# Weight quantisation to ternary shared between ScalarE and VectorE: scale-and-round on ScalarE, one clip on VectorE, with new semaphores and a reordered round loop on both engines

A Trainium2 kernel in raw Bass, reviewed for correctness before it was run.

## The reference

~~~python
import numpy as np
import jax
import jax.numpy as jnp
def _softmax(x, axis=-1):
    return jax.nn.softmax(x, axis=axis)
def _gelu(x):
    return jax.nn.gelu(x, approximate=True)
def _silu(x):
    return jax.nn.silu(x)
def _sigmoid(x):
    return jax.nn.sigmoid(x)
def _layernorm(x, axis=-1, eps=1e-05):
    m = jnp.mean(x, axis=axis, keepdims=True)
    v = jnp.var(x, axis=axis, keepdims=True)
    return (x - m) / jnp.sqrt(v + eps)
def _scatter_add(tgt, idx, src, axis=0):
    return tgt.at[idx].add(src)
def _segment_sum(src, seg, n):
    return jax.ops.segment_sum(src, seg, n)
kernel_name = 'mk_flamingo_gated_d1_seqx_r4_d77ec5'
def setup_inputs(seed: int=0):
    np.random.seed(seed)
    _w = jnp.asarray
    def _rec_inputs():
        import jax
        import jax.numpy as jnp
        _rk = jax.random.key(seed)
        x = -0.000125 + 0.9999 * jax.random.normal(jax.random.fold_in(_rk, 1), (4, 512, 512), jnp.float32)
        _lenS = 512 - jax.random.randint(jax.random.fold_in(_rk, 7), (4,), 0, max(1, 512 // 4) + 1, jnp.int32)
        _lenS2 = 512 - jax.random.randint(jax.random.fold_in(_rk, 8), (4,), 0, max(1, 512 // 4) + 1, jnp.int32)
        itok_BxS_13_99985 = jax.random.randint(jax.random.fold_in(_rk, 11), (4, 512), 13, 99986, jnp.int32)
        _ctx_2048P = jax.random.normal(jax.random.fold_in(_rk, 12), (4, 16, 512), jnp.float32)
        _ctx_2048c = jax.random.dirichlet(jax.random.fold_in(_rk, 512), 0.3 * jnp.ones((16,), jnp.float32), (4, 512))
        _ctx_2048t = jnp.einsum('bsk,bkd->bsd', _ctx_2048c, _ctx_2048P)
        _ctx_2048t = _ctx_2048t * jax.lax.rsqrt(jnp.mean(jnp.square(_ctx_2048t)) + 1e-12) * 0.953939
        ctx_2048 = 6.82029e-06 + 0.0200006 * (_ctx_2048t + 0.3 * jax.random.normal(jax.random.fold_in(_rk, 612), (4, 512, 512), jnp.float32))
        _g = jax.random.normal(jax.random.fold_in(_rk, 9001), (2, 1), jnp.float32)
        _g = jnp.sign(_g) * jnp.maximum(jnp.abs(_g), 1.0) + (_g == 0) * 1.0
        g_xattn = _g[0]
        g_ffn = _g[1]
        return (x, itok_BxS_13_99985, ctx_2048, g_xattn, g_ffn)
    x, itok_BxS_13_99985, ctx_2048, g_xattn, g_ffn = _rec_inputs()
    def _L0_xattn_setup():
        import jax, jax.numpy as jnp
        import numpy as np
        B, S, D = (4, 1024, 512)
        E = 4
        F = 2048 // E
        VOCAB = 25000
        key = jax.random.key(seed)
        k1, k2, k3, k4, k5 = jax.random.split(key, 5)
        hidden_states = jax.random.normal(k1, (B, S, D), dtype=jnp.float32)
        token_ids = jax.random.randint(k2, (B, S), 0, VOCAB, dtype=jnp.int64)
        Wg = jax.random.normal(k3, (E, F, D), dtype=jnp.float32) * 0.02
        Wu = jax.random.normal(k4, (E, F, D), dtype=jnp.float32) * 0.02
        Wd = jax.random.normal(k5, (E, D, F), dtype=jnp.float32) * 0.02
        return {'hidden_states': hidden_states, 'token_ids': token_ids, 'Wg': Wg, 'Wu': Wu, 'Wd': Wd}
    _L0_xattn_all = _L0_xattn_setup()
    _L0_xattn_in = {k: v for k, v in _L0_xattn_all.items() if k in ()}
    del _L0_xattn_all
    def _L0_ffn_setup():
        import jax, jax.numpy as jnp
        import numpy as np
        ACT_BITS = 8
        EPS = 1e-05
        def act_quant(x, bits=ACT_BITS):
            qb = float(2 ** (bits - 1))
            scale = qb / jnp.clip(jnp.max(jnp.abs(x), axis=-1, keepdims=True), EPS)
            xq = jnp.clip(jnp.round(x * scale), -qb, qb - 1) / scale
            return x + jax.lax.stop_gradient(xq - x)
        def weight_quant(w):
            scale = 1.0 / jnp.clip(jnp.mean(jnp.abs(w)), EPS)
            wq = jnp.clip(jnp.round(w * scale), -1.0, 1.0) / scale
            return w + jax.lax.stop_gradient(wq - w)
        def fwht(x):
            shape = x.shape
            n = shape[-1]
            x = x.reshape(-1, n)
            h = 1
            while h < n:
                x = x.reshape(-1, n // (2 * h), 2, h)
                a, b = (x[..., 0, :], x[..., 1, :])
                x = jnp.stack([a + b, a - b], axis=-2).reshape(-1, n)
                h *= 2
            return (x * (1.0 / np.sqrt(n)).astype(np.float32)).reshape(shape)
        def bitlinear(x, w):
            return jnp.einsum('bsh,oh->bso', act_quant(x), weight_quant(w))
        def h_bitlinear(x, w):
            return jnp.einsum('bsh,oh->bso', act_quant(fwht(x)), weight_quant(w))
        key = jax.random.key(seed)
        k1, k2, k3, k4 = jax.random.split(key, 4)
        H, I = (512, 2048)
        B, S = (4, 512)
        std_in = 1.0 / np.sqrt(H)
        std_mid = 1.0 / np.sqrt(I)
        return {'x': jax.random.normal(k1, (B, S, H), dtype=jnp.float32), 'w_gate': jax.random.normal(k2, (I, H), dtype=jnp.float32) * std_in, 'w_up': jax.random.normal(k3, (I, H), dtype=jnp.float32) * std_in, 'w_down': jax.random.normal(k4, (H, I), dtype=jnp.float32) * std_mid}
    _L0_ffn_all = _L0_ffn_setup()
    _L0_ffn_in = {k: v for k, v in _L0_ffn_all.items() if k in ('w_gate', 'w_up', 'w_down')}
    del _L0_ffn_all
    return {'x': x, 'itok_BxS_13_99985': itok_BxS_13_99985, 'ctx_2048': ctx_2048, 'g_xattn': g_xattn, 'g_ffn': g_ffn, 'L0_ffn_w_gate': _L0_ffn_in['w_gate'], 'L0_ffn_w_up': _L0_ffn_in['w_up'], 'L0_ffn_w_down': _L0_ffn_in['w_down']}
def reference(x, itok_BxS_13_99985, ctx_2048, g_xattn, g_ffn, L0_ffn_w_gate, L0_ffn_w_up, L0_ffn_w_down):
    import jax
    import jax.numpy as jnp
    def _L0_xattn_ref(hidden_states, token_ids, Wg, Wu, Wd):
        import jax, jax.numpy as jnp
        import numpy as np
        B, S, D = (4, 1024, 512)
        E = 4
        F = 2048 // E
        VOCAB = 25000
        tokens_per_expert = VOCAB // E
        tid = jnp.clip(token_ids, 0, VOCAB - 1)
        expert_ids = jnp.minimum(tid // tokens_per_expert, E - 1)
        out = jnp.zeros_like(hidden_states)
        for e in range(E):
            g = jax.nn.silu(jnp.einsum('bsd,fd->bsf', hidden_states, Wg[e]))
            u = jnp.einsum('bsd,fd->bsf', hidden_states, Wu[e])
            y = jnp.einsum('bsf,df->bsd', g * u, Wd[e])
            out = jnp.where((expert_ids == e)[..., None], y, out)
        return out
    def _L0_ffn_ref(x, w_gate, w_up, w_down):
        import jax, jax.numpy as jnp
        import numpy as np
        ACT_BITS = 8
        EPS = 1e-05
        def act_quant(x, bits=ACT_BITS):
            qb = float(2 ** (bits - 1))
            scale = qb / jnp.clip(jnp.max(jnp.abs(x), axis=-1, keepdims=True), EPS)
            xq = jnp.clip(jnp.round(x * scale), -qb, qb - 1) / scale
            return x + jax.lax.stop_gradient(xq - x)
        def weight_quant(w):
            scale = 1.0 / jnp.clip(jnp.mean(jnp.abs(w)), EPS)
            wq = jnp.clip(jnp.round(w * scale), -1.0, 1.0) / scale
            return w + jax.lax.stop_gradient(wq - w)
        def fwht(x):
            shape = x.shape
            n = shape[-1]
            x = x.reshape(-1, n)
            h = 1
            while h < n:
                x = x.reshape(-1, n // (2 * h), 2, h)
                a, b = (x[..., 0, :], x[..., 1, :])
                x = jnp.stack([a + b, a - b], axis=-2).reshape(-1, n)
                h *= 2
            return (x * (1.0 / np.sqrt(n)).astype(np.float32)).reshape(shape)
        def bitlinear(x, w):
            return jnp.einsum('bsh,oh->bso', act_quant(x), weight_quant(w))
        def h_bitlinear(x, w):
            return jnp.einsum('bsh,oh->bso', act_quant(fwht(x)), weight_quant(w))
        gate = bitlinear(x, w_gate)
        up = bitlinear(x, w_up)
        intermediate = jax.nn.silu(gate) * up
        return h_bitlinear(intermediate, w_down)
    x = x + jnp.tanh(g_xattn[0]) * _L0_xattn_ref(_layernorm(x, axis=-1), itok_BxS_13_99985, ctx_2048, ctx_2048, ctx_2048)
    x = x + jnp.tanh(g_ffn[0]) * _L0_ffn_ref(_layernorm(x, axis=-1), L0_ffn_w_gate, L0_ffn_w_up, L0_ffn_w_down)
    return x
_drawn_inputs = setup_inputs
def setup_inputs(seed=0):
    import zlib
    import numpy as np
    out = dict(_drawn_inputs(seed))
    spreads = {}
    factors = {}
    for name, (base, spread) in spreads.items():
        noise = np.random.default_rng([zlib.crc32(name.encode()), seed]).standard_normal(out[name].shape)
        drawn = base * np.exp(spread * noise) if base else spread * noise
        out[name] = jnp.asarray(drawn.astype(out[name].dtype))
    for name, factor in factors.items():
        out[name] = (out[name] * factor).astype(out[name].dtype)
    return out
~~~

## The kernel before

This version passed the check below.

Parts that the change does not touch are left out, as marked.

~~~python
from contextlib import ExitStack
import concourse.bass as bass
from concourse import mybir
F32 = mybir.dt.float32
F32R = mybir.dt.float32r
BF16 = mybir.dt.bfloat16
I32 = mybir.dt.int32
ALU = mybir.AluOpType
ACT = mybir.ActivationFunctionType
AX_X = mybir.AxisListType.X
P = 128
T = 2048
D = 512
F = 2048
E = 4
NT = T // P
DC = D // P
FC = F // P
NQ = F // 512
VOCAB = 25000
PER_EXPERT = VOCAB // E
NI = NT + E - 1
N_LEAD = NT - 3
LN_EPS = 1e-5
Q_EPS = 1e-5
QB = 128.0
MAGIC = 12582912.0
HAD_SCALE = float(F) ** -0.5
C_ID, C_H, C_TRI, C_ONE, C_IOTA = 0, P, 2 * P, 3 * P, 4 * P
C_TOK, C_ROW = 5 * P, 5 * P + NT
C_PART, C_N = 5 * P + 2 * NT, 5 * P + 2 * NT + 4
def ds(i, n=1):
    return bass.ds(i, n)
class Steps:
    def __init__(self, eng, sem, base=0):
        self.eng, self.sem, self.base, self.n = eng, sem, base, 0
    def did(self, ins):
# ... lines 38 to 40 left out
    def wait(self, number=None):
        self.eng.wait_ge(self.sem, self.base + (self.n if number is None else number))
def gated_moe_bitnet_kernel(nc, x, ids, ctxt, wgate, wup, wdown, gates, consts, out):
    with ExitStack() as persistent:
        def sb(name, shape, dt, stack=persistent):
            return stack.enter_context(nc.sbuf_tensor(name, shape, dt))
        def sem(name):
            return persistent.enter_context(nc.semaphore(name))
# ... lines 49 to 58 left out
        wsum = sb("wsum", [P, 3], F32)
        wmean = sb("wmean", [P, 3], F32)
        wscale = sb("wscale", [P, 3], F32)
        gate_c = sb("gate_c", [P, 1], F32)
        up_c = sb("up_c", [P, 1], F32)
# ... lines 64 to 84 left out
        early = ExitStack()
        stage = sb("stage", [P, 4, 4 * D], F32, early)
        ct_hi = sb("ct_hi", [P, E * DC, D], F32R, early)
        ct_lo = sb("ct_lo", [P, E * DC, D], F32R, early)
# ... lines 89 to 139 left out
        yamax = sb("yamax", [P, 2], F32, late)
        yrec = sb("yrec", [P, 2], F32, late)
        yqs = sb("yqs", [P, 2], F32, late)
        yqs_minus = sb("yqs_minus", [P, 2], F32, late)
        out_s = sb("out_s", [P, NT], F32, late)
        res = sb("res", [P, 2, D], F32, late)
        late.close()
        bank = [persistent.enter_context(nc.psum_tensor(f"bank{b}", [P, 512], F32)) for b in range(8)]
        ps_xT, ps_h, ps_aT, ps_y, ps_rank, ps_order, ps_wsum = (bank[b] for b in (0, 1, 2, 3, 4, 5, 6))
        ps_y_last = bank[4]
        ps_gate, ps_up, ps_mT, ps_had, ps_yT, ps_down, ps_xqT = bank[0], (bank[1], bank[2]), *bank[3:8]
        yT_bf, xqT_bf = (b_[:, 0:D // 2].bitcast(BF16).rearrange("p (b m) -> p b m", m=P) for b_ in (ps_yT, ps_xqT))
        end_mT, end_had, end_yT, end_down = (ps_mT, ps_gate), (ps_had, ps_up[0]), (yT_bf, xqT_bf), (ps_down, ps_up[1])
        in_ids, in_small = sem("in_ids"), sem("in_small")
        in_slot = [sem(f"in_slot{c}") for c in range(4)]
        gathered = [sem(f"gathered{t}") for t in range(7)]
        dve_step, pool_step, act_step = sem("dve_step"), sem("pool_step"), sem("act_step")
        member_set, rank_done, picks_set, order_done, order_set = map(
            sem, ("member_set", "rank_done", "picks_set", "order_done", "order_set"))
        tables_set, tanh_done, id_bf_set = sem("tables_set"), sem("tanh_done"), sem("id_bf_set")
        ct_hi_set, ct_lo_set = sem("ct_hi_set"), sem("ct_lo_set")
        stats_set, rstd_set, xn_set = sem("stats_set"), sem("rstd_set"), sem("xn_set")
        xT_done, xT_hi_set, xT_lo_set = sem("xT_done"), sem("xT_hi_set"), sem("xT_lo_set")
        h_done, sil_set, act_set = sem("h_done"), sem("sil_set"), sem("act_set")
        aT_done, aT_hi_set, aT_lo_set = sem("aT_done"), sem("aT_hi_set"), sem("aT_lo_set")
        y_done, item_done = sem("y_done"), sem("item_done")
        wabs_set, wsum_done = sem("wabs_set"), sem("wsum_done")
        wclip_set, wq_set = sem("wclip_set"), sem("wq_set")
        fstats_set, frstd_set, xq_set = sem("fstats_set"), sem("frstd_set"), sem("xq_set")
        xamax_set, factors_set, xn2_set, xqs_set, xround_set = map(
            sem, ("xamax_set", "factors_set", "xn2_set", "xqs_set", "xround_set"))
        factor_c_set = sem("factor_c_set")
        top_set, xrec_set, yamax_set, yrec_set = map(sem, ("top_set", "xrec_set", "yamax_set", "yrec_set"))
        xqT_done, xqT_set = sem("xqT_done"), sem("xqT_set")
        gate_done, up_done, sg_set, prod_set = sem("gate_done"), sem("up_done"), sem("sg_set"), sem("prod_set")
        mixed_set, mT_done, mT_set = sem("mixed_set"), sem("mT_done"), sem("mT_set")
        had_done, y_set = sem("had_done"), sem("y_set")
        yqs_set, yround_set, yq_set, yq_end_set = map(
            sem, ("yqs_set", "yround_set", "yq_set", "yq_end_set"))
        yT_done, yqT_set, down_done, res_set = sem("yT_done"), sem("yqT_set"), sem("down_done"), sem("res_set")
        stored = [sem("stored0"), sem("stored1")]
        res_free = sem("res_free")
        block = persistent.enter_context(nc.Block())
        W_DRAM = (wgate, wup, wdown)
        @block.sync
        def _(sp):
            sp.dma_start(idt[:, :], ids).then_inc(in_ids, 16)
            sp.dma_start(cst[:, :], consts).then_inc(in_small, 16)
            sp.dma_start(gate_in[:, :], gates).then_inc(in_small, 16)
            for e in range(E):
                sp.dma_start(stage[:, e, :], ctxt[:, e, :]).then_inc(in_slot[e], 16)
            for w in range(3):
                for c in range(4):
                    if w == 0:
                        sp.wait_ge(ct_lo_set, c + 1)
                    else:
                        sp.wait_ge(wq_set, 4 * (w - 1) + c + 1)
                    sp.dma_start(stage[:, c, :], W_DRAM[w][:, c, :]).then_inc(in_slot[c], 16)
        @block.gpsimd
        def _(pool):
# ... lines 200 to 204 left out
            def gather(t):
                pool.indirect_dma_start(out=xs[:, t, :], out_offset=None, in_=x,
                                        in_offset=bass.IndirectOffsetOnAxis(ap=order[:, t:t + 1], axis=0),
                                        bounds_check=T - 1).then_inc(gathered[min(t, 6)], 16)
            def item_scale(k, n):
                b = k % 2
                pool.wait_ge(stats_set, k + 1)
                nc.gpsimd.tensor_scalar(item_var[:, b:b + 1], item_mv[:, b, 1:2], 1.0, LN_EPS, ALU.mult,
                                        ALU.add).then_inc(pool_step, 1)
                pool.wait_ge(pool_step, n + 1)
                nc.gpsimd.tensor_tensor(item_rstd[:, b:b + 1], item_var[:, b:b + 1], neg_half[:, :],
                                        ALU.pow).then_inc(rstd_set, 1)
                return n + 1
            for t in range(4):
                gather(t)
# ... lines 220 to 229 left out
            def ffn_scale(t, n):
                b = t % 2
                pool.wait_ge(fstats_set, t + 1)
                nc.gpsimd.tensor_scalar(ffn_var[:, b:b + 1], ffn_mv[:, b, 1:2], 1.0, LN_EPS, ALU.mult,
                                        ALU.add).then_inc(pool_step, 1)
                pool.wait_ge(pool_step, n + 1)
                nc.gpsimd.tensor_tensor(ffn_rstd[:, b:b + 1], ffn_var[:, b:b + 1], neg_half[:, :],
                                        ALU.pow).then_inc(pool_step, 1)
                pool.wait_ge(pool_step, n + 2)
                nc.gpsimd.tensor_scalar(ffn_shift[:, b:b + 1], ffn_mv[:, b, 0:1], ffn_rstd[:, b:b + 1], -1.0,
                                        ALU.mult, ALU.mult).then_inc(frstd_set, 1)
                return n + 2
            def x_int_scale(t):
                b = t % 2
# ... lines 244 to 286 left out
        def _(pe):
# ... lines 288 to 316 left out
            def up_product(k, b, first=False):
                e = expert_of(k)
                pe.wait_ge(ct_hi_set, e + 1)
                pe.wait_ge(ct_lo_set, e + 1)
                pe.wait_ge(xT_hi_set, k + 1)
# ... lines 322 to 358 left out
            def gate_up(t, b, n):
# ... lines 360 to 368 left out
                last.then_inc(gate_done, 1)
                if not (isinstance(q, int) and q < 2):
                    pe.wait_ge(prod_set, q - 1)
                for c in range(DC):
# ... lines 373 to 377 left out
            x_int_transposes(0, 0)
            pe.wait_ge(wq_set, 8)
            gate_up(0, 0, 0)
            down_product(NI - 1, ps_y_last)
# ... lines 382 to 406 left out
            def body(t, b, gu=True, had_=True, down=True, down_last=True, xt=True):
                for n in range(NQ):
# ... lines 409 to 412 left out
                    if y_quarter:
                        y_transposes(t_down, b_down, m, yT_bf)
                    if gu and not (isinstance(t, int) and t == 0 and n == 0):
                        gate_up(t, b, n)
                    if xt and n == 3:
                        x_int_transposes(t + 1, 1 - b)
                    if had_:
                        q = (t - 2) * NQ + n
                        if not (isinstance(q, int) and q == 0):
                            pe.wait_ge(y_set, q)
                        hadamard(t - 2, n, ps_had)
                    if y_quarter:
                        if m == 0 and not (isinstance(t, int) and t == 3):
                            pe.wait_ge(res_set, t - 3)
                        down_product_int(t_down, m, ps_down)
            def tail():
                A, B, C = NT - 3, NT - 2, NT - 1
# ... lines 430 to 446 left out
                for i, (t, m) in enumerate(quarters):
# ... lines 448 to 452 left out
                    down_product_int(t, m, end_down[t - B])
            pe.wait_ge(wq_set, 12)
            for t in range(4):
                body(t, t % 2, had_=t >= 2, down=t >= 3, down_last=False)
# ... lines 457 to 459 left out
                    body(t + b, b)
            for t in range(NT - 2, NT + 1):
                body(t, t % 2, gu=t < NT, xt=t < NT - 1)
            tail()
        @block.scalar
        def _(act_e):
            act_e.wait_ge(in_small, 32)
            nc.scalar.activation(tanh_g[:, :], gate_in[:, :], ACT.Tanh).then_inc(tanh_done, 1)
            nc.scalar.activation(item_var[:, :], gate_in[:, :], ACT.Silu).then_inc(act_step, 1)
            for e in range(E):
                act_e.wait_ge(in_slot[e], 16)
                nc.scalar.activation(ct_hi[:, e * DC:(e + 1) * DC, :].rearrange("p c n -> p (c n)"), stage[:, e, :],
                                     ACT.Copy).then_inc(ct_hi_set, 1)
            def x_upper(k, b):
                act_e.wait_ge(xT_done, k + 1)
                nc.scalar.activation(xT_hi[:, :], ps_xT[:, :], ACT.Copy).then_inc(xT_hi_set, 1)
            def silu_h(k, first=False):
                act_e.wait_ge(h_done, k + 1)
                nc.scalar.activation(sil, ps_h[:, :], ACT.Silu).then_inc(sil_set, 1)
            def a_upper(k):
                act_e.wait_ge(aT_done, k + 1)
                nc.scalar.activation(aT_hi[:, :], ps_aT[:, :], ACT.Copy).then_inc(aT_hi_set, 1)
            def weight_abs(w, c):
                act_e.wait_ge(in_slot[c], w * 16 + 32)
                nc.scalar.activation(wq[:, 2, c * F:(c + 1) * F], stage[:, c, :], ACT.Abs,
                                     accum_out=wabs[:, c:c + 1]).then_inc(wabs_set, 1)
            def weight_round(w, c):
                act_e.wait_ge(wclip_set, w * 4 + (c + 1))
                act_e.wait_ge(ct_hi_set, E)
                nc.scalar.activation(wq[:, ds(w), c * F:(c + 1) * F].rearrange("p a n -> p (a n)"), stage[:, c, :], ACT.Copy,
                                     bias=-MAGIC).then_inc(wq_set, 1)
            x_upper(0, 0)
            silu_h(0)
            x_upper(1, 1)
            a_upper(0)
            def ln_normalise(t, b):
                act_e.wait_ge(frstd_set, t + 1)
                act_e.wait_ge(ct_hi_set, E)
                nc.scalar.activation(xn2[:, b, :], xs[:, ds(t), :].rearrange("p a n -> p (a n)"), ACT.Identity,
                                     scale=ffn_rstd[:, b:b + 1], bias=ffn_shift[:, b:b + 1]).then_inc(xn2_set, 1)
            def ln_round(t, b):
                act_e.wait_ge(xqs_set, t + 1)
                nc.scalar.activation(xn2[:, b, :], xn2[:, b, :], ACT.Copy, bias=MAGIC,
                                     scale=xqs[:, b:b + 1]).then_inc(xround_set, 1)
            def x_int_evacuate(t, b):
                act_e.wait_ge(xqT_done, t + 1)
                nc.scalar.activation(xqT[:, b, :, :], xqT_bf[:, :, :], ACT.Copy).then_inc(xqT_set, 1)
            def round_(w, last=False):
                for i in range(6):
                    k = w * 6 + (i + 1)
                    if 1 <= i <= 2:
                        weight_abs(w, 2 * i - 1)
                    if i >= 3:
                        weight_round(w, i - 3)
                    silu_h(k)
                    if last and i == 5:
                        ln_round(0, 0)
                    if not (last and i == 5):
                        x_upper(k + 1, i % 2)
                    if i < 2:
                        weight_abs(w, 2 * i)
                    a_upper(k)
                    if last and i == 4:
                        ln_normalise(0, 0)
                if last:
                    x_int_evacuate(0, 0)
                weight_round(w, 3)
            with act_e.Fori(0, 2) as w:
                round_(w)
            round_(2, last=True)
            def y_round(b, m):
                quarter = y[:, b, 512 * m:512 * (m + 1)]
                nc.scalar.activation(quarter, quarter, ACT.Copy, bias=MAGIC,
                                     scale=yqs[:, b:b + 1]).then_inc(yround_set, 1)
            def mT_evacuate(t, n, bank_):
                q = t * NQ + n
                act_e.wait_ge(mT_done, q + 1)
                if not (isinstance(q, int) and q < 2):
                    act_e.wait_ge(had_done, q - 1)
                nc.scalar.activation(mT[:, n % 2, :, :].rearrange("p c m -> p (c m)"), bank_[:, :],
                                     ACT.Copy).then_inc(mT_set, 1)
            def yqT_evacuate(t, m, bank_):
                q = t * NQ + m
                act_e.wait_ge(yT_done, q + 1)
                if not (isinstance(q, int) and q < 2):
                    act_e.wait_ge(down_done, q - 1)
                nc.scalar.activation(yqT[:, m % 2, :, :], bank_[:, :, :], ACT.Copy, scale=-1.0,
                                     bias=QB - 1).then_inc(yqT_set, 1)
            def y_evacuate(t, b, n, bank_):
                act_e.wait_ge(had_done, t * NQ + n + 1)
                nc.scalar.activation(y[:, b, 512 * n:512 * (n + 1)], bank_[:, :], ACT.Copy).then_inc(y_set, 1)
            def y_cut(t, b, m):
                act_e.wait_ge(yround_set, t * NQ + m + 1)
                nc.scalar.activation(yq[:, b, 512 * m:512 * (m + 1)], y[:, b, 512 * m:512 * (m + 1)], ACT.Relu,
                                     scale=-1.0, bias=relu_top[:, :]).then_inc(yq_set, 1)
            def body(t, b, gu=True, had_=True, rnd=True, rnd_last=True, down=True, down_last=True, xt=True):
                for n in range(NQ):
# ... lines 557 to 564 left out
                    if gu:
                        q = t * NQ + n
                        act_e.wait_ge(gate_done, q + 1)
                        if not (isinstance(q, int) and q < 2):
                            act_e.wait_ge(prod_set, q - 1)
                        if n == 0:
                            act_e.wait_ge(factors_set, t + 1)
                        nc.scalar.activation(sg[:, n % 2, :], ps_gate[:, :], ACT.Silu,
                                             scale=gate_s[:, b:b + 1]).then_inc(sg_set, 1)
                    if rounding and n == 1:
                        act_e.wait_ge(yqs_set, t_rnd + 1)
                        y_round(b_rnd, m)
                    if rounding:
# ... lines 578 to 586 left out
            def tail():
                A, B, C = NT - 3, NT - 2, NT - 1
# ... lines 589 to 600 left out
                for t in (B, C):
                    for m in range(1 if t == B else 0, NQ):
                        yqT_evacuate(t, m, end_yT[m % 2])
            act_e.wait_ge(top_set, 1)
            for t in range(4):
                body(t, t % 2, had_=t >= 2, rnd=t >= 3, rnd_last=False, down=t >= 3, down_last=False)
            with act_e.Fori(2, NT // 2 - 1) as pair:
                for b in range(2):
                    t = pair * 2
# ... lines 610 to 612 left out
            tail()
        @block.vector
        def _(dve):
            tt, ts, stt = nc.vector.tensor_tensor, nc.vector.tensor_scalar, nc.vector.scalar_tensor_tensor
            st = Steps(dve, dve_step)
            nc.vector.memset(relu_top[:, :], MAGIC + QB - 1).then_inc(top_set, 1)
            dve.wait_ge(in_ids, 16)
            for e in range(1, E):
                st.did(ts(member[:, e, :], idt[:, :], float(PER_EXPERT * e), None, ALU.is_ge))
            st.did(nc.vector.memset(incl[:, :], 1.0))
            st.wait()
            st.did(ts(member[:, 0, :], member[:, 1, :], -1.0, 1.0, ALU.mult, ALU.add))
            for e in range(1, E - 1):
                last = tt(member[:, e, :], member[:, e, :], member[:, e + 1, :], ALU.subtract)
            last.then_inc(member_set, 1)
            def ct_lower(e):
                dve.wait_ge(ct_hi_set, e + 1)
                hi = ct_hi[:, e * DC:(e + 1) * DC, :].rearrange("p c n -> p (c n)")
                lo = ct_lo[:, e * DC:(e + 1) * DC, :].rearrange("p c n -> p (c n)")
                tt(lo, stage[:, e, :], hi.bitcast(F32), ALU.subtract).then_inc(ct_lo_set, 1)
            dve.wait_ge(in_small, 32)
            nc.vector.tensor_copy(ident_bf[:, :], ident).then_inc(id_bf_set, 1)
            st.did(nc.vector.tensor_copy(iota_bf[:, :], cst[:, C_IOTA:C_IOTA + P]))
            dve.wait_ge(rank_done, 1)
            st.did(nc.vector.tensor_copy(total[:, :], ps_order[:, 64:128]))
            st.wait()
            st.did(nc.vector.tensor_tensor_scan(excl[:, :], incl[:, :], total[:, :], 0.0, ALU.mult, ALU.add))
            st.wait()
            st.did(tt(excl[:, :], excl[:, :], total[:, :], ALU.subtract))
            st.wait()
            pl = place[:, :, :].rearrange("p e t -> p (e t)")
            st.did(tt(pl, ps_rank[:, 0:64], excl[:, :], ALU.add))
            st.wait()
            st.did(tt(pl, pl, member[:, :, :].rearrange("p e t -> p (e t)"), ALU.mult))
# ... lines 647 to 669 left out
            stt(order[:, :], order_part[:, 0, :], float(P), order_part[:, 1, :], ALU.mult,
                ALU.add).then_inc(order_set, 1)
            ct_lower(0)
            row0 = cst[:, C_ROW:C_ROW + NT]
            places = cst[:, C_TOK:C_TOK + NT]
            part = cst[:, C_PART:C_PART + 1]
            firsts = excl[:, :].rearrange("p (e t) -> p e t", e=E)[:, :, 0]
            st.did(nc.vector.tensor_copy(start[:, 0:E], firsts))
            st.did(nc.vector.memset(start[:, E:E + 1], float(T)))
            st.did(nc.vector.tensor_copy(start_i[:, :], firsts))
            st.wait()
            st.did(ts(cut_i[:, :], start_i[:, :], 7, None, ALU.logical_shift_right))
            st.did(ts(tile_e[:, :], row0, start[:, 1:2], None, ALU.is_ge))
            st.did(ts(place_e[:, :], places, start[:, 1:2], None, ALU.is_ge))
            for e in range(2, E):
                st.wait()
                st.did(stt(tile_e[:, :], row0, start[:, e:e + 1], tile_e[:, :], ALU.is_ge, ALU.add))
                st.did(stt(place_e[:, :], places, start[:, e:e + 1], place_e[:, :], ALU.is_ge, ALU.add))
            st.wait()
            st.did(tt(base_mask[:, :], place_e[:, :], tile_e[:, :], ALU.is_equal))
            st.did(ts(cut[:, :], cut_i[:, :], float(NT - 1), None, ALU.min))
            st.wait()
            st.did(ts(cut_row[:, :], cut[:, :], float(P), None, ALU.mult))
            st.wait()
            st.did(ts(cut_place[:, :], cut_row[:, :], part, None, ALU.add))
            st.wait()
            st.did(tt(cut_mask[:, :, 0], cut_place[:, 1:E], start[:, 1:E], ALU.is_ge))
# ... lines 697 to 705 left out
            L, X = N_LEAD, N_LEAD + E - 1
            st.did(ts(weight[:, 0:L], base_mask[:, 0:L], g, None, ALU.mult))
            st.did(ts(weight[:, L:X], cut_mask[:, :, 3], g, None, ALU.mult))
            st.did(ts(weight[:, X:NI], base_mask[:, L:NT], g, None, ALU.mult))
            nc_copy = nc.vector.tensor_copy
            st.did(nc_copy(exp_tab[:, 0:L], tile_e[:, 0:L]))
            st.did(nc_copy(exp_tab[:, L:X], cst[:, C_IOTA + 1:C_IOTA + E]))
# ... lines 713 to 717 left out
            def tile_of(k):
                if isinstance(k, int) and k < N_LEAD:
                    return k
                return dve.value_load(tile_tab[0:1, ds(k)], min_val=0, max_val=NT - 1)
            def rows(tau):
                return xs[:, ds(tau), :].rearrange("p a n -> p (a n)")
            def stats(k, b, s):
                tau = tile_of(k)
                s.did(nc.vector.bn_stats(item_stats[:, b, :], rows(tau)))
                s.wait()
                nc.vector.memset(spacer[:, :], 0.0)
                nc.vector.bn_aggr(item_mv[:, b, :], item_stats[:, b, :]).then_inc(stats_set, 1)
            def normalise(k, b, updates=None):
                tau = tile_of(k)
                if updates is not None:
                    dve.wait_ge(item_done, updates)
                dve.wait_ge(rstd_set, k + 1)
                dve.wait_ge(stats_set, k + 1)
                ts(xn[:, b, :], rows(tau), item_mv[:, b, 0:1], item_rstd[:, b:b + 1], ALU.subtract,
                   ALU.mult).then_inc(xn_set, 1)
            def x_lower(k, b):
                dve.wait_ge(xT_hi_set, k + 1)
                tt(xT_lo[:, :], ps_xT[:, :], xT_hi[:, :].bitcast(F32), ALU.subtract).then_inc(xT_lo_set, 1)
            def act_mul(k):
                dve.wait_ge(sil_set, k + 1)
                tt(act, ps_h[:, :], sil, ALU.mult).then_inc(act_set, 1)
            def a_lower(k):
                dve.wait_ge(aT_hi_set, k + 1)
                tt(aT_lo[:, :], ps_aT[:, :], aT_hi[:, :].bitcast(F32), ALU.subtract).then_inc(aT_lo_set, 1)
            def update(k, bank_=ps_y):
                tau = tile_of(k)
                dve.wait_ge(y_done, k + 1)
                stt(rows(tau), bank_[:, :], weight[:, ds(k)], rows(tau), ALU.mult, ALU.add).then_inc(item_done, 1)
            dve.wait_ge(gathered[0], 16)
            stats(0, 0, st)
            dve.wait_ge(gathered[1], 16)
            stats(1, 1, st)
            normalise(0, 0)
            ct_lower(1)
            x_lower(0, 0)
            ct_lower(2)
            normalise(1, 1)
            dve.wait_ge(gathered[2], 16)
            stats(2, 0, st)
            ct_lower(3)
            act_mul(0)
            x_lower(1, 1)
            normalise(2, 0)
            a_lower(0)
            def ln_stats(t, b, s):
                s.did(nc.vector.bn_stats(ffn_stats[:, b, :], rows(t)))
            def ln_aggregate(t, b, s):
                s.wait()
                nc.vector.memset(spacer[:, :], 0.0)
                nc.vector.bn_aggr(ffn_mv[:, b, :], ffn_stats[:, b, :]).then_inc(fstats_set, 1)
            def ln_max(t, b, s):
                dve.wait_ge(xn2_set, t + 1)
                return s.did(nc.vector.tensor_reduce(xmax[:, b:b + 1], xn2[:, b, :], AX_X, ALU.max,
                                                     apply_absolute_value=True))
            def ln_clip(b, s, max_step):
                s.wait(max_step)
                ts(xamax[:, b:b + 1], xmax[:, b:b + 1], Q_EPS, None, ALU.max).then_inc(xamax_set, 1)
            def ln_reciprocal(t, b):
                dve.wait_ge(xamax_set, t + 1)
                nc.vector.reciprocal(xrec[:, b:b + 1], xamax[:, b:b + 1]).then_inc(xrec_set, 1)
            def ln_quantise(t, b):
                dve.wait_ge(xround_set, t + 1)
                ts(xq[:, b, :], xn2[:, b, :], MAGIC, QB - 1, ALU.subtract, ALU.min).then_inc(xq_set, 1)
            def round_(w, s, last=False):
                for i in range(6):
                    k = w * 6 + (i + 1)
                    b = (i + 1) % 2
                    c = i - 2
                    def clip_above(c):
                        return s.did(ts(stage[:, c, :], stage[:, c, :], wscale[:, ds(w)], 1.0, ALU.mult, ALU.min))
                    if i >= 3:
                        clip_step = clip_above(c)
                    act_mul(k)
                    if last and i == 5:
                        ln_quantise(0, 0)
                    else:
                        x_lower(k + 1, 1 - b)
                    if i == 2:
                        dve.wait_ge(wsum_done, w + 1)
                        s.did(nc.vector.tensor_reduce(wsum[:, ds(w)], ps_wsum[:, 0:4], AX_X, ALU.add))
                        s.wait()
                        s.did(ts(wmean[:, ds(w)], wsum[:, ds(w)], 1.0 / (D * F), Q_EPS, ALU.mult, ALU.max))
                        s.wait()
                        s.did(nc.vector.reciprocal(wscale[:, ds(w)], wmean[:, ds(w)]))
                        s.wait()
                        clip_step = clip_above(c)
                    if i < 3:
                        dve.wait_ge(gathered[i + 3], 16)
                    if i == 3:
                        dve.wait_ge(gathered[6], 16 * (NT - 6))
                    if i > 0:
                        dve.wait_ge(item_done, k - 1)
                    if last and i == 4:
                        for t in range(2):
                            ln_stats(t, t, s)
                            ln_aggregate(t, t, s)
                    if not (last and i >= 4):
                        stats(k + 2, b, s)
                    if i >= 2:
                        s.wait(clip_step)
                        ts(stage[:, c, :], stage[:, c, :], -1.0, MAGIC, ALU.max, ALU.add).then_inc(wclip_set, 1)
                    if last and i == 5:
                        a_lower(k)
                    update(k - 1)
                    if not (last and i == 5):
                        a_lower(k)
                    if not (last and i >= 4):
                        normalise(k + 2, b, updates=k)
                    if last and i == 4:
                        step = ln_max(0, 0, s)
                        ln_clip(0, s, step)
                        ln_reciprocal(0, 0)
                    if last and i == 3:
                        s.did(ts(gate_c[:, :], wmean[:, 0:1], 1.0 / QB, None, ALU.mult))
                        s.did(ts(up_c[:, :], wmean[:, 1:2], HAD_SCALE / QB, None, ALU.mult))
                        ts(down_c[:, :], wmean[:, 2:3], tanh_g[:, 1:2], 1.0 / QB, ALU.mult,
                           ALU.mult).then_inc(factor_c_set, 1)
                dve.wait_ge(item_done, w * 6 + 6)
            base, per = st.n, 6 + 3 + 4
            with dve.Fori(0, 2) as w:
                s = Steps(dve, dve_step, w * per + base)
                round_(w, s)
                assert s.n == per
            st.n += 2 * per
            round_(2, st, last=True)
            dve.wait_ge(wq_set, 12)
            def y_max(t, b, part, quarters, s):
                first, end = quarters
                dve.wait_ge(y_set, t * NQ + end)
                return s.did(nc.vector.tensor_reduce(ymax_part[:, b, part:part + 1], y[:, b, 512 * first:512 * end],
                                                     AX_X, ALU.max, apply_absolute_value=True))
            def y_max_all(b, s, part_step, parts=2):
                s.wait(part_step)
                return s.did(nc.vector.tensor_reduce(ymax[:, b:b + 1], ymax_part[:, b, 0:parts], AX_X, ALU.max))
            def y_clip(t, b, s, max_step):
                dve.wait_ge(factors_set, t + 1)
                s.wait(max_step)
                ts(yamax[:, b:b + 1], ymax[:, b:b + 1], up_s[:, ds(t)], Q_EPS, ALU.mult, ALU.max).then_inc(yamax_set, 1)
            def y_reciprocal(t, b):
                dve.wait_ge(yamax_set, t + 1)
                nc.vector.reciprocal(yrec[:, b:b + 1], yamax[:, b:b + 1]).then_inc(yrec_set, 1)
            def multiply(t, b, n):
                dve.wait_ge(sg_set, t * NQ + (n + 1))
                dve.wait_ge(up_done, t * NQ + (n + 1))
                tt(prod[:, b, 4 * n:4 * n + 4, :].rearrange("p c m -> p (c m)"), ps_up[n % 2][:, :],
                   sg[:, n % 2, :], ALU.mult).then_inc(prod_set, 1)
            def butterfly(b, n, half):
                src = (prod[:, b, :, :], bfly[:, :, :], prod[:, b, :, :], bfly[:, :, :])[n]
                dst = (bfly[:, :, :], prod[:, b, :, :], bfly[:, :, :], mixed[:, b, :, :])[n]
                src, dst = (a.rearrange("p (g two h) m -> p g two (h m)", two=2, h=2 ** n) for a in (src, dst))
                return tt(dst[:, :, half], src[:, :, 0], src[:, :, 1], ALU.subtract if half else ALU.add)
            def finish(t, b, bank_=ps_down):
                dve.wait_ge(down_done, t * NQ + NQ)
                dve.wait_ge(res_free, t + 1)
                stt(res[:, b, :], bank_[:, :], out_s[:, ds(t)], rows(t), ALU.mult, ALU.add).then_inc(res_set, 1)
            def body(t, b, s, gu=True, bf=True, ym=True, rnd=True, fin=True, ln=True, ln2=True):
                o = 1 - b
                for n in range(NQ):
# ... lines 881 to 884 left out
                    if bf:
# ... lines 886 to 889 left out
                        if n == 3:
                            if not (isinstance(t, int) and t < 3):
                                dve.wait_ge(mT_done, (t - 3) * NQ + NQ)
                            butterfly(o, n, 0).then_inc(mixed_set, 1)
                        else:
                            s.did(butterfly(o, n, 0))
                    if rnd and n == 0 and not gu:
                        y_step = y_max(t - 3, o, 1, (2, 4), s)
                    if rnd and n == 1:
# ... lines 899 to 924 left out
            def y_integers(t, b, m):
                quarter = y[:, b, 512 * m:512 * (m + 1)]
                st.did(ts(quarter, quarter, yqs_minus[:, b:b + 1], MAGIC, ALU.mult, ALU.add))
                st.wait()
                ts(yq[:, b, 512 * m:512 * (m + 1)], quarter, MAGIC - (QB - 1), 0.0, ALU.subtract,
                   ALU.max).then_inc(yq_end_set, 1)
            def tail():
                A, B, C = NT - 3, NT - 2, NT - 1
                for t in (B, C):
# ... lines 934 to 940 left out
                    b = t % 2
                    st.did(ts(yqs_minus[:, b:b + 1], yrec[:, b:b + 1], up_s[:, t:t + 1], -QB, ALU.mult, ALU.mult))
                    st.did(ts(out_s[:, t:t + 1], yamax[:, b:b + 1], down_c[:, :], None, ALU.mult))
                    st.wait()
                    for m in range(NQ):
# ... lines 946 to 950 left out
            def flags(t):
                return dict(gu=t < NT, bf=1 <= t <= NT, ym=2 <= t < NT, rnd=3 <= t, fin=4 <= t,
                            ln=t < NT - 1, ln2=t < NT - 2)
            update(NI - 1, ps_y_last)
            dve.wait_ge(item_done, NI)
            for t in range(4):
# ... lines 957 to 984 left out
def kernel(x, itok_BxS_13_99985, ctx_2048, g_xattn, g_ffn, L0_ffn_w_gate, L0_ffn_w_up, L0_ffn_w_down):
# ... lines 986 to 993 left out
    arrays = {
# ... lines 995 to 1000 left out
        "gates_dram": np.tile(np.concatenate([np.asarray(g_xattn), np.asarray(g_ffn)]), (P, 1)),
# ... lines 1002 to 1005 left out
    aps = [nc.dram_tensor(n, a.shape, mybir.dt.from_np(a.dtype), kind="ExternalInput").ap()
           for n, a in arrays.items()]
    out = nc.dram_tensor("out_dram", (T, D), F32, kind="ExternalOutput").ap()
# ... lines 1009 to 1012 left out
~~~

## The change

The change lightens VectorE's part in the ternary weight quantisation that runs under the expert items. ScalarE now scales a staged chunk and rounds it by adding MAGIC in one activation (`weight_round`). VectorE clips it between `MAGIC - 1` and `MAGIC + 1` in one instruction (`weight_clip`), and ScalarE subtracts MAGIC into `wq` (`weight_store`). Two new semaphores, `wscale_set` and `wround_set`, carry the hand-overs, and the VectorE step count per round falls to eight.

~~~diff
--- before.py
+++ after.py
@@ -163,9 +163,9 @@
         h_done, sil_set, act_set = sem("h_done"), sem("sil_set"), sem("act_set")
         aT_done, aT_hi_set, aT_lo_set = sem("aT_done"), sem("aT_hi_set"), sem("aT_lo_set")
         y_done, item_done = sem("y_done"), sem("item_done")
         wabs_set, wsum_done = sem("wabs_set"), sem("wsum_done")
-        wclip_set, wq_set = sem("wclip_set"), sem("wq_set")
+        wscale_set, wround_set, wclip_set, wq_set = map(sem, ("wscale_set", "wround_set", "wclip_set", "wq_set"))
         fstats_set, frstd_set, xq_set = sem("fstats_set"), sem("frstd_set"), sem("xq_set")
         xamax_set, factors_set, xn2_set, xqs_set, xround_set = map(
             sem, ("xamax_set", "factors_set", "xn2_set", "xqs_set", "xround_set"))
         factor_c_set = sem("factor_c_set")
@@ -483,8 +483,13 @@
                 act_e.wait_ge(in_slot[c], w * 16 + 32)
                 nc.scalar.activation(wq[:, 2, c * F:(c + 1) * F], stage[:, c, :], ACT.Abs,
                                      accum_out=wabs[:, c:c + 1]).then_inc(wabs_set, 1)
             def weight_round(w, c):
+                act_e.wait_ge(wscale_set, w + 1)
+                act_e.wait_ge(ct_hi_set, E)
+                nc.scalar.activation(stage[:, c, :], stage[:, c, :], ACT.Copy, bias=MAGIC,
+                                     scale=wscale[:, ds(w)]).then_inc(wround_set, 1)
+            def weight_store(w, c):
                 act_e.wait_ge(wclip_set, w * 4 + (c + 1))
                 act_e.wait_ge(ct_hi_set, E)
                 nc.scalar.activation(wq[:, ds(w), c * F:(c + 1) * F].rearrange("p a n -> p (a n)"), stage[:, c, :], ACT.Copy,
                                      bias=-MAGIC).then_inc(wq_set, 1)
@@ -508,23 +513,26 @@
                 for i in range(6):
                     k = w * 6 + (i + 1)
                     if 1 <= i <= 2:
                         weight_abs(w, 2 * i - 1)
-                    if i >= 3:
-                        weight_round(w, i - 3)
                     silu_h(k)
                     if last and i == 5:
                         ln_round(0, 0)
                     if not (last and i == 5):
                         x_upper(k + 1, i % 2)
                     if i < 2:
                         weight_abs(w, 2 * i)
+                    if i >= 3:
+                        weight_store(w, i - 3)
                     a_upper(k)
+                    if 2 <= i and not (last and i == 5):
+                        weight_round(w, i - 2)
                     if last and i == 4:
                         ln_normalise(0, 0)
                 if last:
                     x_int_evacuate(0, 0)
-                weight_round(w, 3)
+                    weight_round(w, 3)
+                weight_store(w, 3)
             with act_e.Fori(0, 2) as w:
                 round_(w)
             round_(2, last=True)
             def y_round(b, m):
@@ -782,17 +790,17 @@
                 nc.vector.reciprocal(xrec[:, b:b + 1], xamax[:, b:b + 1]).then_inc(xrec_set, 1)
             def ln_quantise(t, b):
                 dve.wait_ge(xround_set, t + 1)
                 ts(xq[:, b, :], xn2[:, b, :], MAGIC, QB - 1, ALU.subtract, ALU.min).then_inc(xq_set, 1)
+            def weight_clip(w, c):
+                dve.wait_ge(wround_set, w * 4 + (c + 1))
+                ts(stage[:, c, :], stage[:, c, :], MAGIC - 1, MAGIC + 1, ALU.max, ALU.min).then_inc(wclip_set, 1)
             def round_(w, s, last=False):
                 for i in range(6):
                     k = w * 6 + (i + 1)
                     b = (i + 1) % 2
-                    c = i - 2
-                    def clip_above(c):
-                        return s.did(ts(stage[:, c, :], stage[:, c, :], wscale[:, ds(w)], 1.0, ALU.mult, ALU.min))
                     if i >= 3:
-                        clip_step = clip_above(c)
+                        weight_clip(w, i - 3)
                     act_mul(k)
                     if last and i == 5:
                         ln_quantise(0, 0)
                     else:
@@ -802,11 +810,9 @@
                         s.did(nc.vector.tensor_reduce(wsum[:, ds(w)], ps_wsum[:, 0:4], AX_X, ALU.add))
                         s.wait()
                         s.did(ts(wmean[:, ds(w)], wsum[:, ds(w)], 1.0 / (D * F), Q_EPS, ALU.mult, ALU.max))
                         s.wait()
-                        s.did(nc.vector.reciprocal(wscale[:, ds(w)], wmean[:, ds(w)]))
-                        s.wait()
-                        clip_step = clip_above(c)
+                        nc.vector.reciprocal(wscale[:, ds(w)], wmean[:, ds(w)]).then_inc(wscale_set, 1)
                     if i < 3:
                         dve.wait_ge(gathered[i + 3], 16)
                     if i == 3:
                         dve.wait_ge(gathered[6], 16 * (NT - 6))
@@ -817,18 +823,8 @@
                             ln_stats(t, t, s)
                             ln_aggregate(t, t, s)
                     if not (last and i >= 4):
                         stats(k + 2, b, s)
-                    if i >= 2:
-                        s.wait(clip_step)
-                        ts(stage[:, c, :], stage[:, c, :], -1.0, MAGIC, ALU.max, ALU.add).then_inc(wclip_set, 1)
-                    if last and i == 5:
-                        a_lower(k)
-                    update(k - 1)
-                    if not (last and i == 5):
-                        a_lower(k)
-                    if not (last and i >= 4):
-                        normalise(k + 2, b, updates=k)
                     if last and i == 4:
                         step = ln_max(0, 0, s)
                         ln_clip(0, s, step)
                         ln_reciprocal(0, 0)
@@ -836,10 +832,11 @@
                         s.did(ts(gate_c[:, :], wmean[:, 0:1], 1.0 / QB, None, ALU.mult))
                         s.did(ts(up_c[:, :], wmean[:, 1:2], HAD_SCALE / QB, None, ALU.mult))
                         ts(down_c[:, :], wmean[:, 2:3], tanh_g[:, 1:2], 1.0 / QB, ALU.mult,
                            ALU.mult).then_inc(factor_c_set, 1)
+                weight_clip(w, 3)
                 dve.wait_ge(item_done, w * 6 + 6)
-            base, per = st.n, 6 + 3 + 4
+            base, per = st.n, 6 + 2
             with dve.Fori(0, 2) as w:
                 s = Steps(dve, dve_step, w * per + base)
                 round_(w, s)
                 assert s.n == per
~~~

## The check

The check is the build for the chip, then a run in the instruction-level simulator with its race detector on. The run must end, and the outputs must be finite and agree with the reference within bounds. The ways it can end:

A. it passes
B. a data race: two accesses to the same memory (SBUF, PSUM or DRAM) that nothing orders, a PSUM bank conflict among them
C. a semaphore race: a wait that different increments can meet, or an increment or clear that is not ordered with a wait and can change what the wait sees
D. deadlock or hang: instructions wait on each other for ever, whether the build finds the cycle, the simulator stops, or the run times out
E. NaN or inf turns up in an output or on the way
F. wrong values: finite, but they differ from the reference by more than the check allows
G. a read of memory that was never written or still holds another tile's data, or an access out of bounds
H. the build refuses the kernel: no space, an operand or instruction that the hardware rules do not allow, or a check of the builder such as low-precision accumulation
I. the chip stops the program with an error

## The review, before the run

The new quantisation chain comes first.

**wscale.** VectorE's `reciprocal(...)` now does `.then_inc(wscale_set, 1)` once per round. `weight_round` waits for `w + 1`. Safe.

**stage[c].**
- The DMA fill is ordered by `in_slot[c]` through `weight_abs`.
- `weight_round` rewrites the chunk in place. For every c this comes after all four abs reads, by the chain `wabs_set`, PE, `wsum_done`, `wscale_set`.
- `weight_clip` waits for `wround_set` at `w * 4 + (c + 1)`, and `weight_store` waits for `wclip_set` at the same count.
- For w = 1 and 2, SP refills a slot only after `wq_set`.
- Each of the three semaphores rises by four per round: ScalarE rounds c = 0..3 at i = 2..5 (c = 3 after the loop in the last round), and clips and stores run c = 0..2 at i = 3..5 plus c = 3 at the end.

Safe.

**Step count.** Six `stats` steps plus `wsum` and `wmean` give 8, which matches `per = 6 + 2`. The build assert holds, and `st.n += 2 * per` stays consistent.

**Numerics.** Scaling, adding MAGIC and clipping at MAGIC ± 1 gives the same ternary values as clipping before rounding. An `ACT.Copy` with a pointer scale and a MAGIC bias is already used by `ln_round`. Two more semaphores add little to the total.

**The VectorE round body deserves the least trust.** The hunk at old line 817 deletes ten lines, and only three of them are the old clip. The others are `a_lower(k)` in both positions, `update(k - 1)`, and `normalise(k + 2, b, updates=k)`. No later hunk puts them back: the next one adds only `weight_clip(w, 3)`. After `stats(k + 2, b, s)` the body goes straight to `if last and i == 4:`.

What is left outside the loop:
- `normalise` for items 0, 1 and 2, so `xn_set` stops at 3.
- `a_lower(0)`, so `aT_lo_set` stops at 1.
- `update(NI - 1, ps_y_last)` after all rounds. It is the only remaining increment of `item_done`, which therefore stays at 0 during the rounds.

Trace of w = 0:
- **i = 0, k = 1.** `act_mul(1)` and `x_lower(2, 0)` can run, because item 2 was normalised in the prologue. `stats(3, 1, s)` runs and Pool can produce `rstd_set` = 4. Nothing normalises item 3, lowers item 1's activations or adds item 0 to `xs`.
- **i = 1, k = 2.** `x_lower(3, 0)` waits for `xT_hi_set` at 4. That needs `x_upper(3)`, which waits for `xT_done` at 4. That needs PE to transpose a normalised item 3, and its `xn_set` increment never comes.
- Even without that wait, a later one in the same trip is `dve.wait_ge(item_done, k - 1)`, which is `item_done >= 1`. It would be met by `update(0)`, which VectorE no longer issues.

The other engines stop behind this. PE lacks `xn_set` 4 and `aT_lo_set` 2. ScalarE sits in `x_upper(3)`. Pool lacks `stats_set` 5. SP waits for `wq_set` 1, which comes only after the `wscale` stage at i = 2. No queue can advance, so the new quantisation chain is never reached.

**Could a race be reported earlier?** Up to the stall the instructions are those of the version that passed, minus some VectorE work. In the one completed body (i = 0), `stats(3, 1)` reuses `item_mv[:, 1]` after the prologue's `normalise(1, 1)`, as before. The `sil`, `ps_h`, `ps_xT` and `xT_hi` hand-overs keep their semaphores. The consumers of the deleted work wait rather than read early, so wrong values or NaN cannot reach an output before the stall.

**Could the build refuse it?** `c`, `clip_above` and `clip_step` were removed together with their uses, and the assert holds. The operand forms are ones already in the kernel, but for the register offset in ScalarE's `scale=wscale[:, ds(w)]`.

Chances: A 1%, B 2%, C 1%, D 93%, E 0%, F 1%, G 1%, H 1%, I 0%.
Forecast: D

## The result

The version deadlocked.

~~~text
DeadlockException: Deadlock detected!
simulate(): machine quiescent with 33 timeline(s) still parked — deadlock:
  core 0 I-154: parked on SemWait { wait: SyncWait { sync_type: semaphore, id: 126, ant_name: Some("stats_set"), wait_mode: sem_ge_imm, wait_value: Some(5), wait_reg: None }, receive_overhead_ns: 35 }
  core 0 I-156: parked on DeviceAcquire { device: Engine { engine: Pool, component: WAIT_STAGE }, role: OTHER, parts: DeviceParts { mask: 65535, mode: 0 } }
  core 0 I-158: parked on DeviceAcquire { device: Engine { engine: Pool, component: WAIT_STAGE }, role: OTHER, parts: DeviceParts { mask: 65535, mode: 0 } }
  core 0 I-160: parked on DeviceAcquire { device: Engine { engine: Pool, component: WAIT_STAGE }, role: OTHER, parts: DeviceParts { mask: 65535, mode: 0 } }
  core 0 I-162: parked on DeviceAcquire { device: Engine { engine: Pool, component: WAIT_STAGE }, role: OTHER, parts: DeviceParts { mask: 65535, mode: 0 } }
  core 0 I-164: parked on DeviceAcquire { device: Engine { engine: Pool, component: WAIT_STAGE }, role: OTHER, parts: DeviceParts { mask: 65535, mode: 0 } }
  core 0 I-166: parked on DeviceAcquire { device: Engine { engine: Pool, component: WAIT_STAGE }, role: OTHER, parts: DeviceParts { mask: 65535, mode: 0 } }
  core 0 I-168: parked on DeviceAcquire { device: Engine { engine: Pool, component: WAIT_STAGE }, role: OTHER, parts: DeviceParts { mask: 65535, mode: 0 } }
  core 0 I-170: parked on DeviceAcquire { device: Engine { engine: Pool, component: WAIT_STAGE }, role: OTHER, parts: DeviceParts { mask: 65535, mode: 0 } }
  core 0 I-178: parked on DeviceAcquire { device: Engine { engine: Pool, component: ISSUE_QUEUE }, role: OTHER, parts: DeviceParts { mask: 65535, mode: 0 } }
  core 0 I-3652: parked on SemWait { wait: SyncWait { sync_type: semaphore, id: 129, ant_name: Some("xT_done"), wait_mode: sem_ge_reg, wait_value: None, wait_reg: Some("Activation_tmp_3649") }, receive_overhead_ns: 8 }
  core 0 I-3654: parked on DeviceAcquire { device: Engine { engine: Activation, component: WAIT_STAGE }, role: OTHER, parts: DeviceParts { mask: 65535, mode: 0 } }
  core 0 I-3656: parked on DeviceAcquire { device: Engine { engine: Activation, component: WAIT_STAGE }, role: OTHER, parts: DeviceParts { mask: 65535, mode: 0 } }
  core 0 I-3658: parked on DeviceAcquire { device: Engine { engine: Activation, component: WAIT_STAGE }, role: OTHER, parts: DeviceParts { mask: 65535, mode: 0 } }
  core 0 I-3660: parked on DeviceAcquire { device: Engine { engine: Activation, component:
~~~

## The repair

A later version passed the same check. Against the failing version:

~~~diff
--- before.py
+++ after.py
@@ -818,18 +818,25 @@
                         dve.wait_ge(gathered[6], 16 * (NT - 6))
                     if i > 0:
                         dve.wait_ge(item_done, k - 1)
                     if last and i == 4:
                         for t in range(2):
                             ln_stats(t, t, s)
                             ln_aggregate(t, t, s)
                     if not (last and i >= 4):
                         stats(k + 2, b, s)
+                    if last and i == 5:
+                        a_lower(k)
+                    update(k - 1)
+                    if not (last and i == 5):
+                        a_lower(k)
+                    if not (last and i >= 4):
+                        normalise(k + 2, b, updates=k)
                     if last and i == 4:
                         step = ln_max(0, 0, s)
                         ln_clip(0, s, step)
                         ln_reciprocal(0, 0)
                     if last and i == 3:
                         s.did(ts(gate_c[:, :], wmean[:, 0:1], 1.0 / QB, None, ALU.mult))
                         s.did(ts(up_c[:, :], wmean[:, 1:2], HAD_SCALE / QB, None, ALU.mult))
                         ts(down_c[:, :], wmean[:, 2:3], tanh_g[:, 1:2], 1.0 / QB, ALU.mult,
                            ALU.mult).then_inc(factor_c_set, 1)
~~~

## Why

**The fault.** The old-line-817 hunk was meant to take out VectorE's second clip. It removed ten lines of `round_`, and only the first three belonged to the clip. The other seven carried the expert items forward:
- `a_lower(k)` in its two alternative positions
- `update(k - 1)`
- `normalise(k + 2, b, updates=k)`

No other hunk put them back. The calls left are `normalise` for items 0 to 2, `a_lower(0)`, and one `update(NI - 1, ps_y_last)` after all rounds.

**Code order in the first trip (w = 0).**
- VectorE, i = 0, k = 1: `act_mul(1)`, `x_lower(2, 0)`, `stats(3, 1, s)`. Before the change, `update(0)`, `a_lower(1)` and `normalise(3, ...)` came next; now nothing does.
- VectorE, i = 1, k = 2: `act_mul(2)`, `x_lower(3, ...)`, `dve.wait_ge(item_done, k - 1)` with value 1, then `stats(4, ...)`.
- ScalarE, i = 1: `silu_h(2)`, then `x_upper(3, ...)`, which waits for `xT_done` at 4.
- Pool: `item_scale(4, ...)` waits for `stats_set` at 5.

**The message, worked out.** `stats_set` gets three increments in the prologue and a fourth from `stats(3)`. Pool's I-154 is parked on `stats_set` with `wait_value: Some(5)`, so VectorE did not complete `stats(4)`.

ScalarE is parked on `xT_done`. Its wait value is in a register and is not printed. The fourth `stats_set` increment lies behind `x_lower(2, 0)`, which needs `x_upper(2)` to have run. So the parked wait is the one in `x_upper(3)`, taking Pool to call `item_scale` in item order (those calls are left out above).

VectorE's `x_lower(3)` needs `xT_hi_set` at 4 from that `x_upper(3)`. It in turn needs PE's transposes of item 3, whose input `normalise(3)` no longer exists anywhere. So the root is a missing producer, not a ring of reordered waits. `stats(4)` stands behind `x_lower(3)` on VectorE, so Pool stops too.

A second dead wait stands just behind. `item_done >= 1` was to be met by `update(0)`. The only `update` left comes after the rounds, later on the same VectorE queue.

**The repair.** It restores exactly those seven lines, after `stats(k + 2, b, s)` as before, so it cures the fault. The counts close again:
- `normalise` runs 3 + 16 = 19 times.
- `a_lower` runs 1 + 18 = 19 times.
- `update` runs 18 + 1 = 19 times, which is `NI`.

The wait `dve.wait_ge(item_done, w * 6 + 6)` then has six updates per round behind it.

**What has nothing to do with it.** `weight_round`, `weight_clip`, `weight_store`, `wscale_set`, `wround_set` and `per = 6 + 2` are unchanged in the version that passed. `assert s.n == per` could not catch the loss, because none of the deleted calls counts in `s`.

**Not settled.** The list is cut off, so VectorE's and PE's own entries are not printed. PE's item loop is left out, so whether PE stops first for `xn_set` or for `aT_lo_set` is open.

## On a chip

The fault would hang a chip as well: the engines wait for semaphore increments that never come, because no instruction issues them or the one that would stands behind a stopped wait. The Trainium skill's page on debugging hangs lists an unsatisfiable set of semaphore waits among the usual causes; the missing increments follow from the code, and no chip run is shown.

## The review in hindsight

The review was right. The deciding step was to split the deletion: "The hunk at old line 817 deletes ten lines, and only three of them are the old clip." It then checked that no later hunk restored the rest, and counted the remaining producers of `xn_set`, `aT_lo_set` and `item_done`.

Its predicted stops match the tool text where that is printed: Pool at `stats_set` 5, ScalarE at `xT_done`.

Two small flaws remain. It wrote `x_lower(3, 0)`, but at i = 1 the call is `x_lower(k + 1, 1 - b)` with b = 0, so the second argument is 1; `x_lower` does not use it. It also stated as fact what PE lacks, although PE's waits in the item loop are left out and the counts only make them likely.

## What to carry to other kernels

When a change moves work between engines and deletes a run of lines, sort every deleted line into what the move replaces and what it does not, and find where the second group reappears. For each semaphore those lines increment, count the increments left over all trips against the largest wait. A step-count assert guards only the semaphore it counts: here it held while increments of three other semaphores were missing.
